# Segment sums of the GNN kernel: gathers paced by the tensor engine's walk from a planned table, with deeper one-hot and distance buffers

A Trainium2 kernel in raw Bass, reviewed for correctness before it was run.

## The reference

~~~python
import numpy as np
import jax
import jax.numpy as jnp
def _softmax(x, axis=-1):
    return jax.nn.softmax(x, axis=axis)
def _gelu(x):
    return jax.nn.gelu(x, approximate=True)
def _silu(x):
    return jax.nn.silu(x)
def _sigmoid(x):
    return jax.nn.sigmoid(x)
def _layernorm(x, axis=-1, eps=1e-05):
    m = jnp.mean(x, axis=axis, keepdims=True)
    v = jnp.var(x, axis=axis, keepdims=True)
    return (x - m) / jnp.sqrt(v + eps)
def _scatter_add(tgt, idx, src, axis=0):
    return tgt.at[idx].add(src)
def _segment_sum(src, seg, n):
    return jax.ops.segment_sum(src, seg, n)
kernel_name = 'mk_gnn_preln_d4_gnn_r32_21708d'
def setup_inputs(seed: int=0):
    np.random.seed(seed)
    _w = jnp.asarray
    def _rec_inputs():
        import jax
        import jax.numpy as jnp
        _gk = jax.random.key(seed)
        x = -0.0005121 + 1.001 * jax.random.normal(jax.random.fold_in(_gk, 1), (50000, 64), jnp.float32)
        src = jax.random.randint(jax.random.fold_in(_gk, 2), (50000,), 0, 50000, jnp.int32)
        dst = jnp.minimum((50000 * jax.random.uniform(jax.random.fold_in(_gk, 3), (50000,)) ** 2.0).astype(jnp.int32), 49999)
        _o = jnp.argsort(dst, stable=True)
        src = src[_o]
        dst = dst[_o]
        edge_attr_64 = -5.3897e-05 + 0.999841 * jax.random.normal(jax.random.fold_in(_gk, 12), (50000, 64), jnp.float32)
        edge_type_64 = jax.random.randint(jax.random.fold_in(_gk, 14), (50000,), 0, 64, jnp.int32)
        return (x, src, dst, edge_attr_64, edge_type_64)
    x, src, dst, edge_attr_64, edge_type_64 = _rec_inputs()
    def _L0_gnn_setup():
        import jax, jax.numpy as jnp
        import numpy as np
        N_NODES = 50000
        N_EDGES = 12500
        DIM = 64
        HEADS = 4
        BN_EPS = 1e-05
        def glorot(key, shape, fan_in, fan_out):
            std = np.sqrt(6.0 / (fan_in + fan_out))
            return jax.random.uniform(key, shape, jnp.float32, -std, std)
        def segment_softmax(a, seg, num_segments):
            m = jax.ops.segment_max(a, seg, num_segments=num_segments)
            e = jnp.exp(a - m[seg])
            s = jax.ops.segment_sum(e, seg, num_segments=num_segments)
            return e / (s[seg] + 1e-16)
        key = jax.random.key(seed)
        ks = jax.random.split(key, 6)
        x = jax.random.normal(ks[0], (N_NODES, DIM), jnp.float32)
        edge_attr = jax.random.normal(ks[1], (N_EDGES, DIM), jnp.float32)
        edge_index = jax.random.randint(ks[2], (2, N_EDGES), 0, N_NODES, jnp.int64)
        W = glorot(ks[3], (2 * DIM, HEADS * DIM), 2 * DIM, HEADS * DIM)
        att = glorot(ks[4], (1, HEADS, 2 * DIM), 2 * DIM, 1)
        bias = jnp.zeros((DIM,), jnp.float32)
        bn_gamma = jnp.ones((HEADS,), jnp.float32)
        bn_beta = jnp.zeros((HEADS,), jnp.float32)
        return {'x': x, 'edge_attr': edge_attr, 'W': W, 'att': att, 'bias': bias, 'bn_gamma': bn_gamma, 'bn_beta': bn_beta, 'edge_index': edge_index}
    _L0_gnn_all = _L0_gnn_setup()
    _L0_gnn_in = {k: v for k, v in _L0_gnn_all.items() if k in ('W', 'att', 'bias', 'bn_gamma', 'bn_beta')}
    del _L0_gnn_all
    def _L1_gnn_setup():
        import jax, jax.numpy as jnp
        import numpy as np
        N_NODES = 50000
        N_EDGES = 25000
        D_FEAT = 64
        key = jax.random.key(seed)
        k1, k2, k3 = jax.random.split(key, 3)
        xs = jax.random.normal(k1, (N_NODES, D_FEAT), dtype=jnp.float32)
        src = jax.random.randint(k2, (N_EDGES,), 0, N_NODES, dtype=jnp.int32)
        dst = jax.random.randint(k3, (N_EDGES,), 0, N_NODES, dtype=jnp.int32)
        return {'xs': xs, 'src': src, 'dst': dst}
    _L1_gnn_all = _L1_gnn_setup()
    _L1_gnn_in = {k: v for k, v in _L1_gnn_all.items() if k in ()}
    del _L1_gnn_all
    def _L2_gnn_setup():
        import jax, jax.numpy as jnp
        import numpy as np
        N_NODES = 3125
        N_EDGES = 1250000
        EMBED_DIM = 64
        N_RELATIONS = 64
        key = jax.random.key(seed)
        k1, k2, k3, k4, k5, k6 = jax.random.split(key, 6)
        entity_emb = jax.random.normal(k1, (N_NODES, EMBED_DIM), dtype=jnp.float32)
        heads = jax.random.randint(k2, (N_EDGES,), 0, N_NODES)
        rels = jax.random.randint(k3, (N_EDGES,), 0, N_RELATIONS)
        tails = jax.random.randint(k4, (N_EDGES,), 0, N_NODES)
        rel_embed = 0.01 * jax.random.normal(k5, (N_RELATIONS, EMBED_DIM), dtype=jnp.float32)
        limit = float(np.sqrt(6.0 / (EMBED_DIM + EMBED_DIM)))
        W = jax.random.uniform(k6, (EMBED_DIM, EMBED_DIM), dtype=jnp.float32, minval=-limit, maxval=limit)
        return {'entity_emb': entity_emb, 'heads': heads, 'rels': rels, 'tails': tails, 'rel_embed': rel_embed, 'W': W}
    _L2_gnn_all = _L2_gnn_setup()
    _L2_gnn_in = {k: v for k, v in _L2_gnn_all.items() if k in ('rel_embed', 'W')}
    del _L2_gnn_all
    def _L3_gnn_setup():
        import jax, jax.numpy as jnp
        import numpy as np
        N_NODES = 3125
        N_EDGES = 50000
        IN_FEATS = 64
        OUT_FEATS = 64
        K_HOPS = 2
        key = jax.random.key(seed)
        k1, k2, k3, k4, k5, k6, k7 = jax.random.split(key, 7)
        feat = jax.random.normal(k1, (N_NODES, IN_FEATS), dtype=jnp.float32)
        src = jax.random.randint(k2, (N_EDGES,), 0, N_NODES, dtype=jnp.int64)
        dst = jax.random.randint(k3, (N_EDGES,), 0, N_NODES, dtype=jnp.int64)
        s = 1.0 / np.sqrt(IN_FEATS)
        W = jax.random.uniform(k4, (OUT_FEATS, IN_FEATS), jnp.float32, -s, s)
        b = jax.random.uniform(k5, (OUT_FEATS,), jnp.float32, -s, s)
        Wr = jax.random.uniform(k6, (OUT_FEATS, IN_FEATS), jnp.float32, -s, s)
        br = jax.random.uniform(k7, (OUT_FEATS,), jnp.float32, -s, s)
        return {'feat': feat, 'W': W, 'b': b, 'Wr': Wr, 'br': br, 'src': src, 'dst': dst}
    _L3_gnn_all = _L3_gnn_setup()
    _L3_gnn_in = {k: v for k, v in _L3_gnn_all.items() if k in ('W', 'b', 'Wr', 'br')}
    del _L3_gnn_all
    return {'x': x, 'src': src, 'dst': dst, 'edge_attr_64': edge_attr_64, 'edge_type_64': edge_type_64, 'L0_gnn_W': _L0_gnn_in['W'], 'L0_gnn_att': _L0_gnn_in['att'], 'L0_gnn_bias': _L0_gnn_in['bias'], 'L0_gnn_bn_gamma': _L0_gnn_in['bn_gamma'], 'L0_gnn_bn_beta': _L0_gnn_in['bn_beta'], 'L2_gnn_rel_embed': _L2_gnn_in['rel_embed'], 'L2_gnn_W': _L2_gnn_in['W'], 'L3_gnn_W': _L3_gnn_in['W'], 'L3_gnn_b': _L3_gnn_in['b'], 'L3_gnn_Wr': _L3_gnn_in['Wr'], 'L3_gnn_br': _L3_gnn_in['br']}
def reference(x, src, dst, edge_attr_64, edge_type_64, L0_gnn_W, L0_gnn_att, L0_gnn_bias, L0_gnn_bn_gamma, L0_gnn_bn_beta, L2_gnn_rel_embed, L2_gnn_W, L3_gnn_W, L3_gnn_b, L3_gnn_Wr, L3_gnn_br):
    import jax
    import jax.numpy as jnp
    def _L0_gnn_ref(x, edge_attr, W, att, bias, bn_gamma, bn_beta, edge_index):
        import jax, jax.numpy as jnp
        import numpy as np
        N_NODES = 50000
        N_EDGES = 12500
        DIM = 64
        HEADS = 4
        BN_EPS = 1e-05
        def glorot(key, shape, fan_in, fan_out):
            std = np.sqrt(6.0 / (fan_in + fan_out))
            return jax.random.uniform(key, shape, jnp.float32, -std, std)
        def segment_softmax(a, seg, num_segments):
            m = jax.ops.segment_max(a, seg, num_segments=num_segments)
            e = jnp.exp(a - m[seg])
            s = jax.ops.segment_sum(e, seg, num_segments=num_segments)
            return e / (s[seg] + 1e-16)
        act = jax.nn.softplus
        i, j = (edge_index[0], edge_index[1])
        x_i = x[i]
        x_j = x[j]
        out_i = act(jnp.concatenate([x_i, edge_attr], -1) @ W).reshape(-1, HEADS, DIM)
        out_j = act(jnp.concatenate([x_j, edge_attr], -1) @ W).reshape(-1, HEADS, DIM)
        alpha = act((jnp.concatenate([out_i, out_j], -1) * att).sum(-1))
        mu = alpha.mean(0)
        var = alpha.var(0)
        alpha = (alpha - mu) * jax.lax.rsqrt(var + BN_EPS) * bn_gamma + bn_beta
        alpha = act(alpha)
        alpha = segment_softmax(alpha, i, N_NODES)
        msg = out_j * alpha[:, :, None]
        aggr = jax.ops.segment_sum(msg, i, num_segments=N_NODES)
        out = aggr.mean(1) + bias
        return out
    def _L1_gnn_ref(xs, src, dst):
        import jax, jax.numpy as jnp
        import numpy as np
        N_NODES = 50000
        N_EDGES = 25000
        D_FEAT = 64
        gathered = xs[src]
        sums = jax.ops.segment_sum(gathered, dst, num_segments=N_NODES)
        counts = jax.ops.segment_sum(jnp.ones((src.shape[0],), dtype=xs.dtype), dst, num_segments=N_NODES)
        return sums / jnp.maximum(counts, 1.0)[:, None]
    def _L2_gnn_ref(entity_emb, heads, rels, tails, rel_embed, W):
        import jax, jax.numpy as jnp
        import numpy as np
        N_NODES = 3125
        N_EDGES = 1250000
        EMBED_DIM = 64
        N_RELATIONS = 64
        n, D = entity_emb.shape
        e_h = entity_emb[heads]
        e_t = entity_emb[tails]
        e_r = rel_embed[rels]
        gate = jnp.tanh(e_h + e_r)
        score = jnp.sum(e_t * gate, axis=-1)
        score = score - jax.lax.stop_gradient(jnp.max(score))
        exp_s = jnp.exp(score)
        s_sum = jax.ops.segment_sum(exp_s, heads, num_segments=n)
        attn = exp_s / (s_sum[heads] + 1e-10)
        agg = jax.ops.segment_sum(attn[:, None] * e_t, heads, num_segments=n)
        out = (entity_emb + agg) @ W.T
        return jax.nn.leaky_relu(out, negative_slope=0.2)
    def _L3_gnn_ref(feat, W, b, Wr, br, src, dst):
        import jax, jax.numpy as jnp
        import numpy as np
        N_NODES = 3125
        N_EDGES = 50000
        IN_FEATS = 64
        OUT_FEATS = 64
        K_HOPS = 2
        n = feat.shape[0]
        deg = jax.ops.segment_sum(jnp.ones_like(dst, dtype=feat.dtype), dst, num_segments=n)
        inv_sqrt = jnp.where(deg > 0, deg, 1.0) ** (-0.5)
        h = feat
        for _ in range(K_HOPS):
            h = h * inv_sqrt[:, None]
            msg = h[src]
            h = jax.ops.segment_sum(msg, dst, num_segments=n)
            h = h * inv_sqrt[:, None]
        out = h @ W.T + b
        out = out + feat @ Wr.T + br
        return out
    edge_index = jnp.stack([src, dst])
    h = jnp.maximum(_layernorm(x, axis=-1), 0.0)
    x = x + _L0_gnn_ref(h, edge_attr_64, L0_gnn_W, L0_gnn_att, L0_gnn_bias, L0_gnn_bn_gamma, L0_gnn_bn_beta, edge_index)
    h = jnp.maximum(_layernorm(x, axis=-1), 0.0)
    x = x + _L1_gnn_ref(h, src, dst)
    h = jnp.maximum(_layernorm(x, axis=-1), 0.0)
    x = x + _L2_gnn_ref(h, src, edge_type_64, dst, L2_gnn_rel_embed, L2_gnn_W)
    h = jnp.maximum(_layernorm(x, axis=-1), 0.0)
    x = x + _L3_gnn_ref(h, L3_gnn_W, L3_gnn_b, L3_gnn_Wr, L3_gnn_br, src, dst)
    return x
_drawn_inputs = setup_inputs
def setup_inputs(seed=0):
    import zlib
    import numpy as np
    out = dict(_drawn_inputs(seed))
    spreads = {'L0_gnn_bias': (0.0, 0.1), 'L0_gnn_bn_gamma': (1.0, 0.6), 'L0_gnn_bn_beta': (0.0, 2.0)}
    factors = {'L2_gnn_rel_embed': 45.608}
    for name, (base, spread) in spreads.items():
        noise = np.random.default_rng([zlib.crc32(name.encode()), seed]).standard_normal(out[name].shape)
        drawn = base * np.exp(spread * noise) if base else spread * noise
        out[name] = jnp.asarray(drawn.astype(out[name].dtype))
    for name, factor in factors.items():
        out[name] = (out[name] * factor).astype(out[name].dtype)
    return out
~~~

## The kernel before

This version passed the check below.

Parts that the change does not touch are left out, as marked.

~~~python
import concourse.bass as bass
from concourse import mybir
from contextlib import ExitStack
P = 128
D = 64
N = 50000
TILES = 392
NPAD = TILES * P
K = 4
CHUNK = K * P
CHUNKS = TILES // K
LAST_REAL = N - (CHUNKS - 1) * CHUNK
NS = {"first": 5, "l0": 5, "l2": 6}
OS = 6
GS = 4
LAG = 2
ROWS = 8
NCHUNKS = TILES // ROWS
SORT_N = 1 << 16
SORT_F = SORT_N // P
HEADS = 4
SPLIT = 32384
NEG_TOP = 0xFFFF - 0x80
POS_OFF = SPLIT - 0x80
BIG = 1e30
CLAMP = 30.0
LOG_TOP = 40.0
LN_EPS = 1e-5
SEGS = 32
SEG_LEN = NPAD // SEGS
STEPS = 2 * TILES
GROUPS = STEPS // 4
REGS = 20
RING = 16
WIDE = D + 1
ROOT_GUESS = float(0x1FBD1DF5)
EDGE, SRC, DST = range(3)
fp32 = mybir.dt.float32
bf16 = mybir.dt.bfloat16
i32 = mybir.dt.int32
u32 = mybir.dt.uint32
ALU = mybir.AluOpType
ACT = mybir.ActivationFunctionType
AX = mybir.AxisListType.X
def gnn_kernel(nc, x, rec, src, dst, ident, w0, att, bias0, gamma, beta, samehead,
               rel, w2, w3, b3, br3, out):
    ctx = ExitStack()
    def dram(name, shape, dt=fp32):
        return nc.dram_tensor(name, shape, dt, kind="Internal").ap()
# ... lines 50 to 64 left out
    with ctx:
        def sb_in(c, name, shape, dt=fp32):
            return c.enter_context(nc.sbuf_tensor("sb_" + name, shape, dt))
        def ps_in(c, name, shape):
            return c.enter_context(nc.psum_tensor("ps_" + name, shape, fp32))
        def sem_in(c, name):
            return nc.alloc_semaphore(name=name)
        def sb(name, shape, dt=fp32):
            return sb_in(ctx, name, shape, dt)
        def sem(name):
            return ctx.enter_context(nc.semaphore(name))
        by_src = sb("by_src", [P, SORT_F, 3], i32)
        by_dst = sb("by_dst", [P, SORT_F], i32)
        type_of = sb("type_of", [P, TILES])
        inv_cnt = sb("inv_cnt", [P, TILES])
        inv_root = sb("inv_root", [P, TILES])
        near_key = [sb(f"near_key{a}", [P, STEPS]) for a in range(2)]
        step_table = [sb(f"step_table{a}", [1, GROUPS // 2 * REGS], i32) for a in range(2)]
        chunk_end = [sb(f"chunk_end{a}", [1, 64], i32) for a in range(2)]
        lane = sb("lane", [P, P])
        eye = sb("eye", [P, P])
        pid = sb("pid", [P, 1])
        minus_half = sb("minus_half", [P, ROWS])
        ready = sem("ready")
        node_stack = ExitStack()
        node = [sb_in(node_stack, f"node{a}", [P, SORT_F + 2]) for a in range(2)]
        def await_in_loop(eng, semaphore, value):
            eng.wait_ge(semaphore, value)
            eng.sem_inc(ready, 1)
        def fresh(m, slots):
            return isinstance(m, int) and m < slots
        def pipeline(eng, count, parts, slots=2, peel_last=False):
            most = max(lag for _, lag in parts)
            low = (most + 2 * slots - 1) // slots * slots
# ... lines 99 to 135 left out
        def node_pass(kind, x_in, x_new, h_new):
# ... lines 137 to 139 left out
            with ExitStack() as c:
# ... lines 141 to 215 left out
                def _(pool):
# ... lines 217 to 219 left out
                    def norm_part(m, s, h, first):
# ... lines 221 to 227 left out
                        pool.tensor_tensor(norm[s][:, :, :], cent[s][:, :, :],
                                           rstd[s][:, :].rearrange("p (k o) -> p k o", o=1).to_broadcast([P, ROWS, D]),
                                           ALU.mult).then_inc(node_norm, 1)
                    def bias(m, s, h, first):
                        await_in_loop(pool, node_x, xbase + m + 1)
                        if not first:
# ... lines 234 to 294 left out
                def _(act):
# ... lines 296 to 300 left out
                    def slope(m, s, h, first):
# ... lines 302 to 304 left out
                        nc.scalar.activation(tmp[s % 2][:, :, :].rearrange("p k f -> p (k f)"), ps_z[s % 2][:, 0:ROWS * D], ACT.Copy,
                                             scale=0.2).then_inc(fs["zs"], 1)
                    def square(m, s, h, first):
                        act.wait_ge(node_cent, base + m + 1)
# ... lines 309 to 311 left out
                    def relu(m, s, h, first):
                        act.wait_ge(node_norm, base + m + 1)
                        if not first:
                            if kind == "l2":
                                act.wait_ge(fs["ht"], m + 1 - ns)
                            else:
                                act.wait_ge(node_h_out[s], h * 16 + hb[s])
                        nc.scalar.activation(hn[s][:, :, :], norm[s][:, :, :], ACT.Relu).then_inc(node_h, 1)
                    def turn_h(m, s, h, first):
                        act.wait_ge(fs["ht"], m + 1)
# ... lines 322 to 328 left out
                if kind == "l2":
                    @block.tensor
                    def _(pe):
# ... lines 332 to 348 left out
                        def turn_h(m, s, h, first):
# ... lines 350 to 355 left out
                            ins.then_inc(fs["ht"], 1)
                        def last(m, s, h, first):
                            await_in_loop(pe, fs["htc"], m + 1)
                            if not fresh(m, 2):
# ... lines 360 to 373 left out
        FS = 6
        FRONT = 50
# ... lines 376 to 396 left out
        def fetch(pool, lo, hi):
            for m in range(lo, hi):
                pool.wait_ge(held_in[m % FS], 16 * (m // FS + 1))
                for k in range(K):
                    pool.indirect_dma_start(held[m % FS][:, k, D:2 * D], None, h0,
                                            bass.IndirectOffsetOnAxis(far[:, m * K + k:m * K + k + 1], 0)).then_inc(held_got[m % FS], 16)
        with ExitStack() as c:
            c.enter_context(nc.cleanup_on_exit())
# ... lines 405 to 436 left out
            FIRST_CROSS = 10
            TURNS = 2 * (17 - FIRST_CROSS)
            @block.sync
            def _(sp):
                sp.dma_start(raw[0][:, :], src.rearrange("(p f) -> p f", p=P)).then_inc(loaded, 16)
                sp.dma_start(raw[1][:, :], dst.rearrange("(p f) -> p f", p=P)).then_inc(loaded, 16)
                sp.dma_start(eye[:, :], ident).then_inc(loaded, 16)
                sp.dma_start(far[:, :], dst[0:NPAD].rearrange("(p t) -> p t", p=P)).then_inc(far_in, 16)
                hold(sp, 0, FRONT)
# ... lines 446 to 452 left out
            def _(dve):
# ... lines 454 to 461 left out
                dve.wait_ge(far_in, 16)
                v.tensor_scalar(far_parts[0][:, :], far[:, :], 7, 7, ALU.logical_shift_right, ALU.bitwise_and).then_inc(far_made, 1)
                v.tensor_scalar(far_parts[1][:, :], far[:, :], 127, 3, ALU.bitwise_and, ALU.logical_shift_left).then_inc(far_made, 1)
                v.tensor_scalar(far_parts[2][:, :], far[:, :], 0x1FC00, None, ALU.bitwise_and).then_inc(far_made, 1)
# ... lines 466 to 470 left out
                v.tensor_copy(pid[:, :], pidi[:, :]).then_inc(signed, 1)
                v.tensor_scalar(signs_t[:, 0:1], pidi[:, :], 1, None, ALU.logical_shift_right).then_inc(signed, 1)
                dve.wait_ge(signed, 2)
                v.tensor_tensor(signs_t[:, 1:2], pidi[:, :], signs_t[:, 0:1], ALU.bitwise_xor).then_inc(signed, 1)
# ... lines 475 to 505 left out
                for a in range(2):
                    after(a)
                    flip(a, 0, 1, 1, 0)
                    flip(a, 0, 1, 1, 1)
                def stage(a, bit, last):
                    s, t = key[a][at[a]], key[a][1 - at[a]]
                    sv = s[:, :].rearrange("p (g two s) -> p g two s", two=2, s=1 << bit)
# ... lines 513 to 573 left out
                for a in range(2):
                    after(a)
                    v.scalar_tensor_tensor(node[a][:, 1:SORT_F + 1], high[a][:, :], float(POS_OFF), work[a][:, :],
                                           ALU.add, ALU.add).then_inc(decoded[a], 1)
                def rows(a, to, of):
                    link(a, v.tensor_scalar(high_part[a][:, :], of, 7, 7, ALU.logical_shift_right, ALU.bitwise_and))
                    link(a, v.tensor_scalar(low_part[a][:, :], of, 127, 3, ALU.bitwise_and, ALU.logical_shift_left))
# ... lines 581 to 597 left out
            FINALS = [(0, load_f[0], by_src[:, :, EDGE], 2), (0, row_key, by_src[:, :, SRC], 2),
# ... lines 599 to 651 left out
                act.wait_ge(flags_out, 16)
        with ExitStack() as c:
            c.enter_context(nc.cleanup_on_exit())
            HALF = STEPS // 2
            step_i = sb_in(c, "step_i", [P, STEPS], i32)
            step_no = sb_in(c, "step_no", [P, STEPS])
            lane_i = sb_in(c, "lane_i", [P, P], i32)
            tile_i = sb_in(c, "tile_i", [P, 4], i32)
            tile_no = sb_in(c, "tile_no", [P, 4])
            last_i = [sb_in(c, f"last_i{a}", [P, 4], i32) for a in range(2)]
            last = [sb_in(c, f"last{a}", [P, 4]) for a in range(2)]
            bound = sb_in(c, "bound", [P, 1])
            past = [sb_in(c, f"past{a}", [P, STEPS]) for a in range(2)]
            edge_tile = [sb_in(c, f"edge_tile{a}", [P, STEPS]) for a in range(2)]
            node_tile = [sb_in(c, f"node_tile{a}", [P, STEPS]) for a in range(2)]
            picked = [[sb_in(c, f"picked{a}{j}", [P, STEPS]) for j in range(4)] for a in range(2)]
            below_end = [sb_in(c, f"below_end{a}", [P, STEPS]) for a in range(2)]
            ends = [sb_in(c, f"ends{a}", [P, 1]) for a in range(2)]
            all_ones = sb_in(c, "all_ones", [P, P])
            ei = [sb_in(c, f"ei{a}", [1, STEPS], i32) for a in range(2)]
            ni = [sb_in(c, f"ni{a}", [1, STEPS], i32) for a in range(2)]
            slot_i = [sb_in(c, f"slot_i{a}", [1, STEPS], i32) for a in range(2)]
            part_i = [sb_in(c, f"part_i{a}", [1, GROUPS // 2], i32) for a in range(2)]
            full_i = [sb_in(c, f"full_i{a}", [1, GROUPS // 2], i32) for a in range(2)]
            ps_tile = [ps_in(c, f"p_tile{a}", [P, 2, 512]) for a in range(2)]
            ps_key = [ps_in(c, f"p_key{a}", [P, 2, 512]) for a in range(2)]
            p_made = sem_in(c, "p_made")
# ... lines 679 to 689 left out
            def _(pool):
                for a in range(2):
                    pool.memset(step_table[a][:, :], 0).then_inc(p_made, 1)
                pool.iota(tile_i[:, :], pattern=[[1, 4]], base=0, channel_multiplier=4).then_inc(p_made, 1)
                pool.iota(step_i[:, :], pattern=[[1, STEPS]], base=0, channel_multiplier=0).then_inc(p_made, 1)
                pool.iota(lane_i[:, :], pattern=[[1, P]], base=0, channel_multiplier=0).then_inc(p_made, 1)
                pool.memset(all_ones[:, :], 1.0).then_inc(p_made, 1)
# ... lines 697 to 703 left out
            def _(dve):
# ... lines 705 to 767 left out
                for a in sides:
                    after(a)
                    link(a, v.tensor_scalar(tables[a][:, :, 12:20], of_group(slot_i[a]), float(P), None, ALU.mult))
                    link(a, v.tensor_scalar(tables[a][:, :, 8], part_i[a][:, :], -1.0, float(TILES), ALU.mult, ALU.add))
                    link(a, v.tensor_scalar(tables[a][:, :, 9], full_i[a][:, :], -1.0, float(NCHUNKS), ALU.mult, ALU.add))
                for a in sides:
                    dve.wait_ge(p_key[a], 1)
                    for h in range(2):
                        link(a, v.scalar_tensor_tensor(near_key[a][:, (1 - h) * HALF:(2 - h) * HALF][:, ::-1],
                                                       node_tile[a][:, h * HALF:(h + 1) * HALF], float(P), ps_key[a][:, h, 0:HALF],
                                                       ALU.mult, ALU.subtract))
                for a in sides:
                    dve.wait_ge(p_turned[a], 1)
                    link(a, v.tensor_scalar(chunk_end[a][:, :], ps_tile[a][0:1, 0, 0:64], -1.0, float(STEPS), ALU.mult, ALU.add))
                for a in sides:
                    after(a)
            @block.tensor
            def _(pe):
                pe.wait_ge(p_made, 6)
                for a in range(2):
                    pe.wait_ge(p_past[a], 1)
                    for h in range(2):
                        ins = nc.tensor.matmul(ps_tile[a][:, h, 0:HALF], all_ones[:, :], past[a][:, h * HALF:(h + 1) * HALF],
                                               start=True, stop=True)
                    ins.then_inc(p_tile[a], 1)
                for a in range(2):
                    for j in range(4):
                        pe.wait_ge(p_picked[a], j + 1)
                        for h in range(2):
                            ins = nc.tensor.matmul(ps_key[a][:, h, 0:HALF], node[a][:, 1 + j * P:1 + (j + 1) * P],
                                                   picked[a][j][:, h * HALF:(h + 1) * HALF], start=(j == 0), stop=(j == 3))
                    ins.then_inc(p_key[a], 1)
                for a in range(2):
                    pe.wait_ge(p_ends[a], 1)
                    pe.wait_ge(p_taken[a], 1)
                    nc.tensor.transpose(ps_tile[a][0:1, 0, 0:P], ends[a][:, 0:1], eye[:, :]).then_inc(p_turned[a], 1)
        front_stack.close()
        node_stack.close()
        with ExitStack() as c:
            c.enter_context(nc.cleanup_on_exit())
            cat = [sb_in(c, f"cat{s}", [P, K, 3 * D + 2]) for s in range(GS)]
            ends_row = [sb_in(c, f"ends_row{s}", [P, 4, K], i32) for s in range(GS)]
            xsrc = sb_in(c, "xsrc", [P, CHUNK])
            xdst = [sb_in(c, f"xdst{s}", [P, CHUNK]) for s in range(GS)]
            expd = [sb_in(c, f"expd{q}", [P, K, HEADS * D]) for q in range(2)]
            logd = [sb_in(c, f"logd{q}", [P, K, HEADS * D]) for q in range(2)]
            soft = [sb_in(c, f"soft{s}", [P, K, HEADS * D]) for s in range(GS)]
            both = [sb_in(c, f"both{s}", [P, 2, K, HEADS * D]) for s in range(GS)]
# ... lines 816 to 843 left out
            def _(sp):
# ... lines 845 to 853 left out
                def store_row(m, s, h, first):
                    await_in_loop(sp, a_lrow, m + 1)
                    sp.dma_start(logits[:, bass.ds(m * CHUNK, CHUNK)].rearrange("h (k p) -> k h p", k=K), lrow[s][:, :]).then_inc(lg_out[s], 16)
                pipeline(sp, CHUNKS, [(store, 0), (store_row, 2)], GS)
                for s in range(GS):
# ... lines 859 to 861 left out
            def _(pool):
                for m in range(CHUNKS):
# ... lines 864 to 868 left out
                    for k in range(K):
                        pool.indirect_dma_start(cat[s].bitcast(i32)[:, k, D:3 * D + 2], None, rec2,
                                                bass.IndirectOffsetOnAxis(by_src[:, m * K + k, EDGE:EDGE + 1], 0)).then_inc(rec_in[s], 16)
                    for k in range(K):
                        pool.indirect_dma_start(cat[s][:, k, 0:D], None, h0,
                                                bass.IndirectOffsetOnAxis(by_src[:, m * K + k, SRC:SRC + 1], 0)).then_inc(rec_in[s], 16)
            @block.tensor
            def _(pe):
# ... lines 877 to 896 left out
                def logit(m, s, h, first):
                    await_in_loop(pe, a_alpha, m + 1)
                    if not fresh(m, 1):
                        await_in_loop(pe, a_lrow, m)
                    nc.tensor.transpose(ps_logit[:, :], alpha[s % 2][:, :], eye[:, :]).then_inc(a_logit, 1)
                pipeline(pe, CHUNKS, [(project(0), 1), (turn(0), 0), (project(1), 2), (turn(1), 1), (logit, 4)], GS)
            @block.scalar
            def _(act):
# ... lines 905 to 910 left out
                def exp_log(q):
                    def part(m, s, h, first):
# ... lines 913 to 917 left out
                        if not fresh(m, 1):
                            act.wait_ge(a_soft[q], m)
                        nc.scalar.activation(logd[q][:, :, :], expd[q][:, :, :], ACT.Ln, bias=1.0).then_inc(a_log[q], 1)
                    return part
                def keep(m, s, h, first):
# ... lines 923 to 925 left out
                    nc.scalar.copy(by_src[:, bass.ds(m * K, K), DST], ends_row[s][:, 2, :])
                    nc.scalar.copy(type_of[:, bass.ds(m * K, K)], ends_of[:, :, 3 * D + 1]).then_inc(a_kept, 1)
                def logit_row(m, s, h, first):
                    act.wait_ge(a_logit, m + 1)
# ... lines 930 to 934 left out
            def _(dve):
                def side(m, s, h, first):
                    dve.wait_ge(a_turned[1], m + 1)
                    if not first:
# ... lines 939 to 955 left out
                def logit_of(m, s, h, first):
# ... lines 957 to 960 left out
                    v.tensor_reduce(alpha[s % 2][:, :], both[s][:, :, :, :].rearrange("p q k (h f) -> p (k h) q f", h=HEADS),
                                    mybir.AxisListType.XY, ALU.add).then_inc(a_alpha, 1)
                def rows(m, s, h, first):
                    dve.wait_ge(rec_in[s], h * (32 * K) + 32 * K)
# ... lines 965 to 967 left out
                    r = ends_row[s]
                    v.tensor_scalar(r[:, 0, :], of, 7, 7, ALU.logical_shift_right, ALU.bitwise_and).then_inc(a_rows, 1)
                    v.tensor_scalar(r[:, 1, :], of, 127, 3, ALU.bitwise_and, ALU.logical_shift_left).then_inc(a_rows, 1)
                    dve.wait_ge(a_rows, m * 5 + 2)
                    v.tensor_tensor(r[:, 0, :], r[:, 0, :], r[:, 1, :], ALU.bitwise_or).then_inc(a_rows, 1)
                    v.tensor_scalar(r[:, 3, :], of, 0x1FC00, None, ALU.bitwise_and).then_inc(a_rows, 1)
                    dve.wait_ge(a_rows, m * 5 + 4)
                    v.tensor_tensor(r[:, 2, :], r[:, 0, :], r[:, 3, :], ALU.bitwise_or).then_inc(a_rows, 1)
# ... lines 976 to 981 left out
        with ExitStack() as c:
            c.enter_context(nc.cleanup_on_exit())
            QUARTER = TILES // 4
# ... lines 985 to 1015 left out
            PADS = N - (SEGS - 1) * SEG_LEN
# ... lines 1017 to 1042 left out
            def _(pe):
# ... lines 1044 to 1052 left out
                for n in range(4):
                    pe.wait_ge(m_to_pe, 2 * n + 3)
                    nc.tensor.transpose(ps_r[:, 0:P], col[:, 8:9], eye[:, :])
                    nc.tensor.transpose(ps_r[:, P:2 * P], col[:, 9:10], eye[:, :]).then_inc(m_from_pe, 1)
                    pe.wait_ge(m_to_pe, 2 * n + 4)
                    nc.tensor.matmul(ps_b[:, n:n + 1], row[:, 3, :], one[:, :], start=True, stop=True).then_inc(m_from_pe, 1)
# ... lines 1059 to 1084 left out
            def _(dve):
# ... lines 1086 to 1147 left out
                to_act()
                scan(s2, cont, s3, ALU.add, 2, False)
                op(v.tensor_scalar(s1[:, :], contn[:, :], -1.0, 1.0, ALU.mult, ALU.add))
                op(v.tensor_tensor(s1[:, :], s1[:, :], s2[:, :], ALU.mult))
                scan(s4, contn, s1, ALU.add, 3, True)
                op(v.tensor_scalar(s4[:, :], s4[:, :], 1e-16, None, ALU.add))
                op(v.reciprocal(s2[:, :], s4[:, :]))
                op(v.scalar_tensor_tensor(z[:, :], s3[:, :], 1.0 / HEADS, s2[:, :], ALU.mult, ALU.mult))
                dve.sem_inc(m_done, 1)
        def sum_by(side, name, table=None, kept=None):
            width = D if name in ("msg", "hop0", "hop1") else WIDE
            normed = name in ("msg", "mean")
            HB = 4
            XS = 4
            LANDS = LAG + 2
            with ExitStack() as c:
                c.enter_context(nc.cleanup_on_exit())
                rows = sb_in(c, f"rows_{name}", [P, TILES, WIDE]) if kept is None else kept
                dist = [sb_in(c, f"dist_{name}{s}", [P, 4, P]) for s in range(2)]
                hot = [sb_in(c, f"hot_{name}{s}", [P, 4, P]) for s in range(HB)]
                blank = sb_in(c, f"blank_{name}", [P, 4 * P])
                ob = [sb_in(c, f"ob_{name}{s}", [P, ROWS, D]) for s in range(XS)]
                if name == "msg":
                    SJ = 3
                    sj = [sb_in(c, f"sj{s}", [P, K, HEADS, D]) for s in range(SJ)]
                    pair = [sb_in(c, f"pair{u}", [P, K, 2, D]) for u in range(2)]
                    bias_b = sb_in(c, "bias_b", [P, D])
                    s_sj = [sem_in(c, f"s_sj{s}") for s in range(SJ)]
                    s_bias = sem_in(c, "s_bias")
                    s_share = sem_in(c, "s_share")
                    s_pair = sem_in(c, "s_pair")
                    s_empty = sem_in(c, "s_empty")
                ring = ps_in(c, f"ring_{name}", [P, RING, P])
                s_blank = sem_in(c, f"{name}_blank")
                s_in = [sem_in(c, f"{name}_in{s}") for s in range(LANDS)]
                s_landed = sem_in(c, f"{name}_landed")
                s_dist = sem_in(c, f"{name}_dist")
                s_hot = sem_in(c, f"{name}_hot")
                s_step = sem_in(c, f"{name}_step")
                s_clear = sem_in(c, f"{name}_clear")
                s_ob = sem_in(c, f"{name}_ob")
                s_ob_out = [sem_in(c, f"{name}_ob_out{s}") for s in range(XS)]
                if name in ("mean", "att", "hop1"):
                    x_in = [sb_in(c, f"x_in_{name}{s}", [P, ROWS, D]) for s in range(XS)]
                if name == "msg":
                    x_in = ob
                if name in ("msg", "mean", "att", "hop1"):
                    s_x_in = [sem_in(c, f"x_in_{name}{s}") for s in range(XS)]
                if name == "att":
                    edge = sb_in(c, "y_edge", [P, 1])
                    top = sb_in(c, "y_top", [P, 2])
                    top_row = sb_in(c, "y_top_row", [1, 4])
# ... lines 1200 to 1232 left out
                def _(pool):
# ... lines 1234 to 1240 left out
                    if name == "msg":
                        def load_rows(n):
                            pool.dma_start(sj[n % SJ][:, :, :, :].rearrange("p k h f -> p (k h f)"), sp_j[CHUNKS - 1 - n]).then_inc(s_sj[n % SJ], 16)
                        for n in range(SJ):
                            load_rows(n)
                        for n in range(CHUNKS + 2):
# ... lines 1247 to 1252 left out
                            if 0 <= n - 1 < CHUNKS:
# ... lines 1254 to 1257 left out
                                pool.tensor_tensor(pair[o % 2][:, :, :, :], sj[o % SJ][:, :, 0:2, :], sj[o % SJ][:, :, 2:4, :],
                                                   ALU.add).then_inc(s_pair, 1)
                            if 0 <= n - 2 < CHUNKS:
                                o = n - 2
                                m = CHUNKS - 1 - o
                                pool.wait_ge(s_pair, o + 1)
                                pool.tensor_tensor(rows[:, m * K:(m + 1) * K, 0:D], pair[o % 2][:, :, 0, :], pair[o % 2][:, :, 1, :],
                                                   ALU.add).then_inc(s_landed, K)
                            if 0 <= n - 1 and n - 1 + SJ < CHUNKS:
                                pool.wait_ge(s_pair, n)
                                load_rows(n - 1 + SJ)
                        return
                    def landed(n):
                        pool.wait_ge(s_in[n % LANDS], 16 * (n // LANDS + 1))
                        pool.sem_inc(s_landed, 1)
                    for n in range(TILES):
                        t = TILES - 1 - n
                        pool.indirect_dma_start(rows[:, t, 0:D], None, table,
                                                bass.IndirectOffsetOnAxis(by_dst[:, t:t + 1], 0)).then_inc(s_in[n % LANDS], 16)
                        if n >= LAG:
                            landed(n - LAG)
                    for n in range(TILES - LAG, TILES):
                        landed(n)
                @block.scalar
                def _(act):
                    def apart(g, s, h, first):
                        if not fresh(g, 2):
                            act.wait_ge(s_hot, g - 1)
                        for k in range(4):
                            ins = nc.scalar.activation(dist[s % 2][:, k, :], lane[:, :], ACT.Abs, bias=near_key[side][:, bass.ds(g * 4 + k, 1)])
                        ins.then_inc(s_dist, 1)
                    def match(g, s, h, first):
                        act.wait_ge(s_dist, g + 1)
                        if not first:
                            act.wait_ge(s_step, g * 4 + 4 - 4 * HB)
                        nc.scalar.activation(hot[s][:, :, :], dist[s % 2][:, :, :], ACT.Relu, bias=1.0, scale=-1.0).then_inc(s_hot, 1)
                    if name == "att":
                        act.wait_ge(s_most, 1)
                        nc.scalar.activation(top_row[:, 1:2], top_row[:, 0:1], ACT.Exp).then_inc(s_power, 1)
                    pipeline(act, GROUPS, [(match, 1), (apart, 0)], HB)
                    if name == "mean":
                        act.wait_ge(s_h, NCHUNKS)
                        nc.scalar.activation(inv_root[:, :], inv_cnt[:, :], ACT.Sqrt).then_inc(s_root, 1)
                @block.tensor
                def _(pe):
                    pe.wait_ge(s_blank, 2 if name == "mean" else 1)
                    for b in range(RING // 4):
                        ins = nc.tensor.matmul(ring[:, 4 * b:4 * b + 4, :].rearrange("p a f -> p (a f)"), blank[:, 0:P], blank[:, :],
                                               start=True, stop=True)
                    ins.then_inc(s_empty if name == "msg" else s_clear, 2)
                    if name == "att":
                        pe.wait_ge(s_top, 2)
                        nc.tensor.transpose(ps_top[0:1, 0:P], top[:, 1:2], eye[:, :]).then_inc(s_row, 1)
                        pe.wait_ge(s_edge, 2)
                        pe.wait_ge(s_power, 1)
                        nc.tensor.matmul(ps_top[:, 256:257], ones_row[:, :], top_row[:, 1:2], start=True, stop=True).then_inc(s_row, 1)
                    flat = rows[:, :, :].rearrange("p t f -> p (t f)")
                    slots = ring[:, :, :].rearrange("p a f -> p (a f)")
                    def read(g, lo, hi):
                        _, at = nc.values_load_multi_w_load_instructions(
                            step_table[side][0:1, bass.ds(g * REGS + lo, hi - lo)], engines=(mybir.EngineType.PE,), min_val=0,
                            max_val=TILES * WIDE, skip_runtime_bounds_check_because="the plan bounds each entry")
                        return at
                    def step(g, s, h, first):
                        at = read(g, 0, 12)
                        to = read(g, 12, 20)
                        if kept is None:
                            await_in_loop(pe, s_landed, nc.s_assert_within(at[8], 1, TILES))
                        await_in_loop(pe, s_clear, nc.s_assert_within(at[9], 1, NCHUNKS))
                        await_in_loop(pe, s_hot, g * 2 + 2)
                        for k in range(8):
                            of = nc.s_assert_within(at[k], 0, (TILES - 1) * WIDE, skip_runtime_bounds_check_because="a tile's place")
                            slot = nc.s_assert_within(to[k], 0, (RING - 1) * P, skip_runtime_bounds_check_because="a slot's place")
                            nc.tensor.matmul(slots[:, bass.ds(slot, width)], hot[2 * s + k // 4][:, k % 4, :], flat[:, bass.ds(of, width)],
                                             start=False, stop=False, skip_group_check=True).then_inc(s_step, 1)
                    pipeline(pe, GROUPS // 2, [(step, 0)], HB // 2)
                @block.vector
                def _(dve):
                    v.memset(blank[:, :], 0.0).then_inc(s_blank, 1)
                    ends = {}
                    def complete(m):
                        if m % 4 == 3 or m == NCHUNKS - 1:
                            _, four = nc.values_load_multi_w_load_instructions(
                                chunk_end[side][0:1, m - m % 4:m - m % 4 + 4], engines=(mybir.EngineType.DVE,), min_val=0, max_val=STEPS,
                                skip_runtime_bounds_check_because="a count of steps")
                            ends.update({m - m % 4 + i: e for i, e in enumerate(four)})
                        await_in_loop(dve, s_step, nc.s_assert_within(ends[m], 1, STEPS))
                    def sums(m):
                        return ring[:, m % 2 * ROWS:(m % 2 + 1) * ROWS, :]
# ... lines 1347 to 1531 left out
                def _(sp):
# ... lines 1533 to 1536 left out
                    def load(n):
                        if n >= XS:
                            await_in_loop(sp, s_ob, (n - XS + 1) * ROWS)
                            if name == "msg":
                                await_in_loop(sp, s_h, n - XS + 1)
                                await_in_loop(sp, s_ob_out[n % XS], 16 * (n // XS))
                        sp.dma_start(flat_of(x_in[n % XS]), rows_of({"msg": x, "mean": x1, "att": h2, "hop1": x3}[name], NCHUNKS - 1 - n)).then_inc(s_x_in[n % XS], 16)
                    if name != "hop0":
                        for n in range(XS):
                            load(n)
                    for n in range(NCHUNKS):
                        m = NCHUNKS - 1 - n
                        s = n % XS
                        await_in_loop(sp, s_ob, (n + 1) * ROWS)
                        sp.dma_start(rows_of({"msg": x1, "mean": x2, "att": y2, "hop0": hop0, "hop1": out}[name], m), flat_of(ob[s])).then_inc(s_ob_out[s], 16)
                        if name in ("mean", "att", "hop1") and n + XS < NCHUNKS:
                            load(n + XS)
                        if normed and (n % 2 or n == NCHUNKS - 1):
                            for o in range(n - n % 2, n + 1):
                                await_in_loop(sp, s_h, o + 1)
                                sp.dma_start(rows_of({"msg": h1, "mean": h2}[name], NCHUNKS - 1 - o), flat_of(hn[o % XS])).then_inc(s_h_out[o % XS], 16)
                                if name == "msg" and o + XS < NCHUNKS:
                                    load(o + XS)
# ... lines 1560 to 1569 left out
        with ExitStack() as c:
            c.enter_context(nc.cleanup_on_exit())
            HS = 6
# ... lines 1573 to 1580 left out
            LANDS = LAG + 2
# ... lines 1582 to 1596 left out
            def _(sp):
                sp.dma_start(rel_sb[:, :], rel).then_inc(b_rel, 16)
                def load(m, s, h, first):
                    if not first:
                        await_in_loop(sp, b_hot, m + 1 - HS)
                    sp.dma_start(ty[s][:, :], types_row.rearrange("t p -> (t p)")[bass.ds(m * CHUNK, CHUNK)].rearrange("(o e) -> o e", o=1).to_broadcast([D, CHUNK])).then_inc(b_ty[s], 16)
                pipeline(sp, CHUNKS, [(load, 0)], HS)
            @block.gpsimd
            def _(pool):
# ... lines 1606 to 1609 left out
                for m in range(CHUNKS):
                    if m >= HS:
                        pool.wait_ge(b_pre, m + 1 - HS)
                    for end, of in ((hs[m % HS], SRC), (kept, DST)):
                        for t in range(m * K, (m + 1) * K):
                            pool.indirect_dma_start(end[:, t % K if of == SRC else t, 0:D], None, h2,
                                                    bass.IndirectOffsetOnAxis(by_src[:, t, of:of + 1], 0)).then_inc(b_in[n % LANDS], 16)
                            if n >= LAG:
                                landed(n - LAG)
# ... lines 1619 to 1637 left out
            def _(dve):
                def types(m, s, h, first):
                    dve.wait_ge(b_ty[s], h * 16 + 16)
                    if not fresh(m, 2):
                        dve.wait_ge(b_pre, m - 1)
                    v.tensor_scalar(hot[s % 2][:, :], ty[s][:, :], pid[0:D, 0:1], None, ALU.is_equal).then_inc(b_hot, 1)
                def gated(m, s, h, first):
                    dve.wait_ge(b_gate, m + 1)
# ... lines 1646 to 1649 left out
                    dve.wait_ge(b_prod, m + 1)
                    v.tensor_reduce(scores[:, bass.ds(m * K, K)], prod[s % 2][:, :, :], AX, ALU.add).then_inc(b_score, 1)
                def weigh(m, s, h, first):
                    dve.wait_ge(b_power, m + 1)
# ... lines 1654 to 1656 left out
                pipeline(dve, CHUNKS, [(types, 0), (gated, 1), (weigh, 2)], HS)
                dve.wait_ge(b_row, CHUNKS)
            @block.scalar
            def _(act):
# ... lines 1661 to 1665 left out
                def power(m, s, h, first):
                    act.wait_ge(b_score, m + 1)
                    nc.scalar.activation(kept[:, bass.ds(m * K, K), D], scores[:, bass.ds(m * K, K)], ACT.Exp).then_inc(b_power, 1)
                pipeline(act, CHUNKS, [(tanh, 0), (power, 1)], HS)
        sum_by(0, "att", kept=kept)
# ... lines 1671 to 1674 left out
def _layouts(a):
# ... lines 1676 to 1694 left out
    return {
# ... lines 1696 to 1698 left out
        "gamma": np.tile(np.asarray(a["L0_gnn_bn_gamma"]), SEGS)[:, None],
        "beta": np.tile(np.asarray(a["L0_gnn_bn_beta"]), SEGS)[:, None],
# ... lines 1701 to 1704 left out
def kernel(**inputs):
# ... lines 1706 to 1711 left out
    for name, a in _layouts(inputs).items():
        a = _np.ascontiguousarray(a)
        arrays[f"in_{name}_dram"] = a
        args.append(nc.dram_tensor(f"in_{name}_dram", a.shape, _mybir.dt.from_np(a.dtype), kind="ExternalInput").ap())
    out = nc.dram_tensor("out_dram", (NPAD, D), _mybir.dt.float32, kind="ExternalOutput").ap()
# ... lines 1717 to 1720 left out
~~~

## The change

In the three destination-side sums ("mean", "hop0", "hop1") GpSimd should no longer issue all 392 row gathers as fast as it can. It should stay a bounded distance ahead of the tensor engine's walk over the steps. The planning phase derives a small integer table `pace` from the step at which every fourth edge tile ends, PE counts started groups in `s_walk`, and GpSimd waits on that count once per four tiles. The same sums get eight one-hot buffers and four distance buffers, so ScalarE can run further ahead of the matmuls.

~~~diff
--- before.py
+++ after.py
@@ -31,8 +31,9 @@
 STEPS = 2 * TILES
 GROUPS = STEPS // 4
 REGS = 20
 RING = 16
+PACE = 3
 WIDE = D + 1
 ROOT_GUESS = float(0x1FBD1DF5)
 EDGE, SRC, DST = range(3)
 fp32 = mybir.dt.float32
@@ -80,8 +81,9 @@
         inv_root = sb("inv_root", [P, TILES])
         near_key = [sb(f"near_key{a}", [P, STEPS]) for a in range(2)]
         step_table = [sb(f"step_table{a}", [1, GROUPS // 2 * REGS], i32) for a in range(2)]
         chunk_end = [sb(f"chunk_end{a}", [1, 64], i32) for a in range(2)]
+        pace = sb("pace", [1, P], i32)
         lane = sb("lane", [P, P])
         eye = sb("eye", [P, P])
         pid = sb("pid", [P, 1])
         minus_half = sb("minus_half", [P, ROWS])
@@ -660,8 +662,9 @@
             tile_no = sb_in(c, "tile_no", [P, 4])
             last_i = [sb_in(c, f"last_i{a}", [P, 4], i32) for a in range(2)]
             last = [sb_in(c, f"last{a}", [P, 4]) for a in range(2)]
             bound = sb_in(c, "bound", [P, 1])
+            pace_parts = [sb_in(c, f"pace_part{n}", [1, P], i32) for n in range(2)]
             past = [sb_in(c, f"past{a}", [P, STEPS]) for a in range(2)]
             edge_tile = [sb_in(c, f"edge_tile{a}", [P, STEPS]) for a in range(2)]
             node_tile = [sb_in(c, f"node_tile{a}", [P, STEPS]) for a in range(2)]
             picked = [[sb_in(c, f"picked{a}{j}", [P, STEPS]) for j in range(4)] for a in range(2)]
@@ -778,8 +781,13 @@
                                                        ALU.mult, ALU.subtract))
                 for a in sides:
                     dve.wait_ge(p_turned[a], 1)
                     link(a, v.tensor_scalar(chunk_end[a][:, :], ps_tile[a][0:1, 0, 0:64], -1.0, float(STEPS), ALU.mult, ALU.add))
+                link(1, v.tensor_scalar(pace_parts[0][:, :], ps_tile[1][0:1, 1, 0:P], -1.0, float(STEPS - 1), ALU.mult, ALU.add))
+                after(1)
+                link(1, v.tensor_scalar(pace_parts[1][:, :], pace_parts[0][:, :], 3, None, ALU.logical_shift_right))
+                after(1)
+                link(1, v.tensor_scalar(pace[:, :], pace_parts[1][:, :], 1.0, 1.0, ALU.mult, ALU.add))
                 for a in sides:
                     after(a)
             @block.tensor
             def _(pe):
@@ -799,8 +807,10 @@
                     ins.then_inc(p_key[a], 1)
                 for a in range(2):
                     pe.wait_ge(p_ends[a], 1)
                     pe.wait_ge(p_taken[a], 1)
+                    if a == 1:
+                        nc.tensor.transpose(ps_tile[a][0:1, 1, 0:P], last[a][:, 3:4], eye[:, :])
                     nc.tensor.transpose(ps_tile[a][0:1, 0, 0:P], ends[a][:, 0:1], eye[:, :]).then_inc(p_turned[a], 1)
         front_stack.close()
         node_stack.close()
         with ExitStack() as c:
@@ -1156,15 +1166,16 @@
                 dve.sem_inc(m_done, 1)
         def sum_by(side, name, table=None, kept=None):
             width = D if name in ("msg", "hop0", "hop1") else WIDE
             normed = name in ("msg", "mean")
-            HB = 4
+            HB = 8 if name in ("mean", "hop0", "hop1") else 4
+            DS = HB // 2
             XS = 4
             LANDS = LAG + 2
             with ExitStack() as c:
                 c.enter_context(nc.cleanup_on_exit())
                 rows = sb_in(c, f"rows_{name}", [P, TILES, WIDE]) if kept is None else kept
-                dist = [sb_in(c, f"dist_{name}{s}", [P, 4, P]) for s in range(2)]
+                dist = [sb_in(c, f"dist_{name}{s}", [P, 4, P]) for s in range(DS)]
                 hot = [sb_in(c, f"hot_{name}{s}", [P, 4, P]) for s in range(HB)]
                 blank = sb_in(c, f"blank_{name}", [P, 4 * P])
                 ob = [sb_in(c, f"ob_{name}{s}", [P, ROWS, D]) for s in range(XS)]
                 if name == "msg":
@@ -1183,8 +1194,9 @@
                 s_landed = sem_in(c, f"{name}_landed")
                 s_dist = sem_in(c, f"{name}_dist")
                 s_hot = sem_in(c, f"{name}_hot")
                 s_step = sem_in(c, f"{name}_step")
+                s_walk = sem_in(c, f"{name}_walk")
                 s_clear = sem_in(c, f"{name}_clear")
                 s_ob = sem_in(c, f"{name}_ob")
                 s_ob_out = [sem_in(c, f"{name}_ob_out{s}") for s in range(XS)]
                 if name in ("mean", "att", "hop1"):
@@ -1269,10 +1281,19 @@
                         return
                     def landed(n):
                         pool.wait_ge(s_in[n % LANDS], 16 * (n // LANDS + 1))
                         pool.sem_inc(s_landed, 1)
+                    four = {}
                     for n in range(TILES):
                         t = TILES - 1 - n
+                        below = t // 4 + PACE - 1
+                        if t % 4 == 3 and below < CHUNKS - 1:
+                            if below // 4 not in four:
+                                _, now = nc.values_load_multi_w_load_instructions(
+                                    pace[0:1, below // 4 * 4:below // 4 * 4 + 4], engines=(mybir.EngineType.Pool,), min_val=0,
+                                    max_val=STEPS, skip_runtime_bounds_check_because="a count of groups")
+                                four = {below // 4: now}
+                            await_in_loop(pool, s_walk, nc.s_assert_within(four[below // 4][below % 4], 1, STEPS // 8 + 1))
                         pool.indirect_dma_start(rows[:, t, 0:D], None, table,
                                                 bass.IndirectOffsetOnAxis(by_dst[:, t:t + 1], 0)).then_inc(s_in[n % LANDS], 16)
                         if n >= LAG:
                             landed(n - LAG)
@@ -1280,22 +1301,22 @@
                         landed(n)
                 @block.scalar
                 def _(act):
                     def apart(g, s, h, first):
-                        if not fresh(g, 2):
-                            act.wait_ge(s_hot, g - 1)
+                        if not fresh(g, DS):
+                            act.wait_ge(s_hot, g + 1 - DS)
                         for k in range(4):
-                            ins = nc.scalar.activation(dist[s % 2][:, k, :], lane[:, :], ACT.Abs, bias=near_key[side][:, bass.ds(g * 4 + k, 1)])
+                            ins = nc.scalar.activation(dist[s % DS][:, k, :], lane[:, :], ACT.Abs, bias=near_key[side][:, bass.ds(g * 4 + k, 1)])
                         ins.then_inc(s_dist, 1)
                     def match(g, s, h, first):
                         act.wait_ge(s_dist, g + 1)
                         if not first:
                             act.wait_ge(s_step, g * 4 + 4 - 4 * HB)
-                        nc.scalar.activation(hot[s][:, :, :], dist[s % 2][:, :, :], ACT.Relu, bias=1.0, scale=-1.0).then_inc(s_hot, 1)
+                        nc.scalar.activation(hot[s][:, :, :], dist[s % DS][:, :, :], ACT.Relu, bias=1.0, scale=-1.0).then_inc(s_hot, 1)
                     if name == "att":
                         act.wait_ge(s_most, 1)
                         nc.scalar.activation(top_row[:, 1:2], top_row[:, 0:1], ACT.Exp).then_inc(s_power, 1)
-                    pipeline(act, GROUPS, [(match, 1), (apart, 0)], HB)
+                    pipeline(act, GROUPS, [(match, DS - 1), (apart, 0)], HB)
                     if name == "mean":
                         act.wait_ge(s_h, NCHUNKS)
                         nc.scalar.activation(inv_root[:, :], inv_cnt[:, :], ACT.Sqrt).then_inc(s_root, 1)
                 @block.tensor
@@ -1310,8 +1331,9 @@
                         nc.tensor.transpose(ps_top[0:1, 0:P], top[:, 1:2], eye[:, :]).then_inc(s_row, 1)
                         pe.wait_ge(s_edge, 2)
                         pe.wait_ge(s_power, 1)
                         nc.tensor.matmul(ps_top[:, 256:257], ones_row[:, :], top_row[:, 1:2], start=True, stop=True).then_inc(s_row, 1)
+                    pe.sem_inc(s_walk, 1)
                     flat = rows[:, :, :].rearrange("p t f -> p (t f)")
                     slots = ring[:, :, :].rearrange("p a f -> p (a f)")
                     def read(g, lo, hi):
                         _, at = nc.values_load_multi_w_load_instructions(
@@ -1324,8 +1346,9 @@
                         if kept is None:
                             await_in_loop(pe, s_landed, nc.s_assert_within(at[8], 1, TILES))
                         await_in_loop(pe, s_clear, nc.s_assert_within(at[9], 1, NCHUNKS))
                         await_in_loop(pe, s_hot, g * 2 + 2)
+                        pe.sem_inc(s_walk, 1)
                         for k in range(8):
                             of = nc.s_assert_within(at[k], 0, (TILES - 1) * WIDE, skip_runtime_bounds_check_because="a tile's place")
                             slot = nc.s_assert_within(to[k], 0, (RING - 1) * P, skip_runtime_bounds_check_because="a slot's place")
                             nc.tensor.matmul(slots[:, bass.ds(slot, width)], hot[2 * s + k // 4][:, k % 4, :], flat[:, bass.ds(of, width)],
~~~

## The check

The check is the build for the chip, then a run in the instruction-level simulator with its race detector on. The run must end, and the outputs must be finite and agree with the reference within bounds. The ways it can end:

A. it passes
B. a data race: two accesses to the same memory (SBUF, PSUM or DRAM) that nothing orders, a PSUM bank conflict among them
C. a semaphore race: a wait that different increments can meet, or an increment or clear that is not ordered with a wait and can change what the wait sees
D. deadlock or hang: instructions wait on each other for ever, whether the build finds the cycle, the simulator stops, or the run times out
E. NaN or inf turns up in an output or on the way
F. wrong values: finite, but they differ from the reference by more than the check allows
G. a read of memory that was never written or still holds another tile's data, or an access out of bounds
H. the build refuses the kernel: no space, an operand or instruction that the hardware rules do not allow, or a check of the builder such as low-precision accumulation
I. the chip stops the program with an error

## The review, before the run

**Deadlock between Pool and PE (new cycle).** Pool now waits for PE, and PE already waits for Pool through `s_landed`.
- Before gathering tile t = 4u+3, Pool waits on `pace[u+2]`, which belongs to tile t+8.
- The entry is `((STEPS-1-last)>>3)+1`. With q the reversed step where tile t+8 is first used, the entry is q//8 + 1.
- `s_walk` is 1 before the loop and gains 1 per group, so the wait asks only that groups 0..q//8-1 have started.
- Those groups hold steps before q, so they use tiles t+9 and above and need at most 392-(t+9) landed tiles.
- At that point Pool has issued 391-t gathers and, with `LAG = 2`, has posted 389-t. The margin is six tiles.
- First gated case: t=379, below=96, 10 landed, at most 4 needed.
- PE's other waits, `s_clear` (DVE) and `s_hot` (ScalarE), show no dependence on later gathers.
- The largest wait is about 97 against a final `s_walk` of 99, so it is reachable and inside `s_assert_within(..., 1, STEPS // 8 + 1)`.

**Table contents.** `tile_i` is 4p+j, so `last[a][:, 3:4]` on partition p is tile 4p+3, which matches `below`. Side 1 is the destination side used by the gated sums. Entries 98 and 99 are loaded with group 24 but never used. They may be out of range, but that load skips its bounds check. Gated entries are tiles 11 to 387, all real edges, so q is not negative.

**Plan PSUM.** The new transpose writes bank 1 of `ps_tile[1]`, the old one bank 0. One `p_turned` increment on the later PE instruction covers both, as elsewhere in this kernel. Bank 1 held half of the tile counts. Its readers must be done by `p_ends` and `p_taken`, whose increments are not in the excerpt. `ends` appears to derive from both halves, so `p_ends` should cover DVE's read. If `p_taken` were counted per half, another reader of bank 1 could still be active. The Trainium skill's "PSUM — Partial Sum Buffer" page makes same-bank, same-quadrant overlap an error, so this needs the ordering.

**DVE chain.** The three `pace` operations are separated by `after(1)`, and the closing `after(a)` covers the last write. Pool reads `pace` in a later block, as PE already reads `step_table`. The int32 shift and PSUM-to-int32 forms have precedents.

**ScalarE buffers.** DS=4, HB=8. `apart(g)` waits `s_hot >= g+1-DS`, which is match(g-4), the last reader of `dist[g%4]`. With lag 3, trip i issues match(i-3) before apart(i), which needs only match(i-4), so there is no self-block. `s % DS` equals g % DS because 4 divides 8. For `hot`, `s_step >= 4g+4-32` is the end of group g-8. With HB=4 the formulas reduce to the old ones.

**PE buffers.** Slots are now 4, and `hot[2*s + k//4]` covers eight buffers with `s_hot >= 2g+2`. The remainders (98 mod 4, 196 mod 8) are of a kind `pipeline` already handles for `CHUNKS` with `GS` and `HS`. `low` is 16 for lag 3 and 8 slots, so every loop trip is past its first round.

**Semaphores.** `s_walk` is incremented only by PE, in program order. In "msg" and "att" nobody waits on it, which is harmless, as with `ready`.

**Space.** The deeper buffers add 12 KiB per partition and `pace` 512 B. For "mean" the visible buffers total roughly 182 to 186 KiB with four `hn` tiles. The skill's "SBUF — State Buffer" page gives about 208 KiB usable. Hidden normalisation buffers eat into the rest, but "msg" carries `sj` and `pair` instead of this growth, so the total looks comparable.

**Registers.** PE's loop body now reads 80 table values instead of 40. Earlier reads must already share registers, so liveness should hold.

**Numerics.** The order of matmuls and sums is unchanged.

Least trusted: the hidden meaning of `p_taken` for bank 1, and the SBUF total of "mean".

Chances: A 80%, B 4%, C 1%, D 5%, E 0.5%, F 1.5%, G 1%, H 6%, I 1%.

Forecast: A

## The result

The version passed the check. It also gave the right result on a Trainium2 chip.

## An earlier try

An earlier version of this change read memory that it had not written, or went out of bounds:

~~~text
RuntimeError: Attempt to read data for sbuf tensor sb_pace (id: 17) accessed memory that's partially uninitialized
~~~

From that version to this one:

~~~diff
--- before.py
+++ after.py
@@ -778,21 +778,21 @@
                     for h in range(2):
                         link(a, v.scalar_tensor_tensor(near_key[a][:, (1 - h) * HALF:(2 - h) * HALF][:, ::-1],
                                                        node_tile[a][:, h * HALF:(h + 1) * HALF], float(P), ps_key[a][:, h, 0:HALF],
                                                        ALU.mult, ALU.subtract))
                 for a in sides:
                     dve.wait_ge(p_turned[a], 1)
                     link(a, v.tensor_scalar(chunk_end[a][:, :], ps_tile[a][0:1, 0, 0:64], -1.0, float(STEPS), ALU.mult, ALU.add))
                 link(1, v.tensor_scalar(pace_parts[0][:, :], ps_tile[1][0:1, 1, 0:P], -1.0, float(STEPS - 1), ALU.mult, ALU.add))
                 after(1)
-                link(1, v.tensor_scalar(pace_parts[1][:, 0:CHUNKS], pace_parts[0][:, 0:CHUNKS], 3, None, ALU.logical_shift_right))
+                link(1, v.tensor_scalar(pace_parts[1][:, :], pace_parts[0][:, :], 3, None, ALU.logical_shift_right))
                 after(1)
-                link(1, v.tensor_scalar(pace[:, 0:CHUNKS], pace_parts[1][:, 0:CHUNKS], 1.0, 1.0, ALU.mult, ALU.add))
+                link(1, v.tensor_scalar(pace[:, :], pace_parts[1][:, :], 1.0, 1.0, ALU.mult, ALU.add))
                 for a in sides:
                     after(a)
             @block.tensor
             def _(pe):
                 pe.wait_ge(p_made, 6)
                 for a in range(2):
                     pe.wait_ge(p_past[a], 1)
                     for h in range(2):
                         ins = nc.tensor.matmul(ps_tile[a][:, h, 0:HALF], all_ones[:, :], past[a][:, h * HALF:(h + 1) * HALF],
~~~

## Which parts matter

Each of these was run through the same check:

- the change without its part at lines 1284 to 1293 (from `if not fresh(g, 2):`) of the kernel before: deadlocked ("DeadlockException: Deadlock detected! / simulate(): machine quiescent with 17 timeline(s) still parked — deadlock: /   core 0 I-13156: parked on SemWait { wait: SyncWait { sync_type: semaphore, id: 157, ant_name: Some("mean_walk"), wait_mode: sem_ge_reg, wait_value: None, wait_reg: Some("Pool_tmp_load_sb_pace_13139") }, receive_overhead_ns: 8 }")
- the change without its part at lines 1297 to 1328 (from `pipeline(act, GROUPS, [(match, 1), (apart, 0)], HB)`) of the kernel before: deadlocked ("DeadlockException: Deadlock detected! / simulate(): machine quiescent with 10 timeline(s) still parked — deadlock: /   core 0 I-13151: parked on SemWait { wait: SyncWait { sync_type: semaphore, id: 157, ant_name: Some("mean_walk"), wait_mode: sem_ge_reg, wait_value: None, wait_reg: Some("Pool_tmp_load_sb_pace_13134") }, receive_overhead_ns: 8 }")

## Why

**The new wait of Pool on PE.** PE does `pe.sem_inc(s_walk, 1)` before its loop and again in each `step`, after its waits. Pool waits before a gather with `await_in_loop(pool, s_walk, ...)`. PE in turn waits for Pool through `s_landed`, so the two can close a cycle unless Pool's demand stays behind what it has already posted.

- Before gathering t = 4u+3, Pool reads `pace[u+2]`, which belongs to tile t+8. The entry is q//8 + 1, where q is taken as the first step of the reversed walk that uses that tile. The lines that compute `last` are left out.
- `s_walk` starts at 1, so the wait asks only that groups 0 to q//8-1 have passed their waits. They use tiles t+9 and above and need at most 383-t landings.
- Pool has issued 391-t gathers and, with `LAG = 2`, has posted 389-t. Six are spare.

A `PACE` of 1 would demand up to 391-t landings with 389-t posted. Dropping only the increment before the loop would make the wait cover the group that contains q, whose eight steps may reach past the posted tiles. Both are not run.

No memory rests on this wait: `rows` has one place per tile, so it only throttles, and its failure mode is a hang.

The run without lines 1297 to 1328 shows that the wait is live. By its line numbers that range holds the `pipeline` edit and both `s_walk` increments. Without them nothing shown raises `mean_walk`, and Pool parks on it. The run mixes three edits, so it does not test the lag alone.

**ScalarE's distance buffers.** `pipeline(act, GROUPS, [(match, DS - 1), (apart, 0)], HB)` puts match(g-3) in trip g. With DS=4, `act.wait_ge(s_hot, g + 1 - DS)` in apart(g) needs match(g-4), which is issued in trip g-1.

The run without lines 1284 to 1293 keeps the lag of 3 but restores `act.wait_ge(s_hot, g - 1)`. Apart(2) in trip 2 then waits for match(0), which stands in trip 3 on the same engine. ScalarE blocks itself, PE gets no `s_hot`, and Pool parks on `mean_walk`. The printed line shows only Pool; the rest of the chain is read from the code. The lag of 3 needs the looser wait, and the looser wait needs the four buffers.

**One-hot buffers.** `act.wait_ge(s_step, g * 4 + 4 - 4 * HB)` with HB=8 is the end of group g-8, the last reader of that slot. PE's index `hot[2 * s + k // 4]` covers eight buffers because its slot count is `HB // 2`.

**Reading `pace`.** Pool loads four entries at a time. The first gated load, at t=379 with below=96, takes columns 96 to 99. The earlier try wrote `pace[:, 0:CHUNKS]`, which ends at column 97. Columns 98 and 99 fit the tool's message that `sb_pace` is "partially uninitialized". The code now writes `pace[:, :]`, and the table passes. The two extra values never reach a wait, since `below < CHUNKS - 1` excludes them, but they are still loaded. `chunk_end` already followed this pattern: all 64 columns are written and it is loaded in fours.

**Plan PSUM.** The extra transpose writes bank 1 of `ps_tile[1]` before the one that carries `p_turned`. The Trainium skill's "TensorE: Matmul & The Clock Gate" page says matmuls complete in program order, so one increment covers both. That earlier readers of bank 1 are done rests on `p_ends` and `p_taken`, whose increments are left out; the race detector raised nothing.

**Not settled.** No run shows whether the pacing saves time, and none shows which other values of `PACE` hold.

## On a chip

The simulator pass left a chip run open, and the version then gave the right result on a Trainium2 chip. The Trainium skill's "PSUM — Partial Sum Buffer" page says a sequencer-only increment can fire while earlier engine work is still in flight; by the code this is harmless for `s_walk`, which guards no memory. Nothing shown tells how the timing of the pacing compares between simulator and chip.

## The review in hindsight

The forecast was right. The deciding step was the count in the Pool and PE cycle, "Pool has issued 391-t gathers and, with `LAG = 2`, has posted 389-t. The margin is six tiles". The second was the ScalarE check, "which needs only match(i-4), so there is no self-block". The run with the old wait under the new lag deadlocks, as that check implies.

One gap is in the table check: "Entries 98 and 99 are loaded with group 24 but never used. They may be out of range, but that load skips its bounds check." This found the exact columns on which the earlier try fits its failure, but closed the point on value and use. The simulator refuses a load of unwritten bytes whether or not the value is used. In the lines shown, what closes it is that `pace[:, :]`, both `pace_parts` writes and the transpose `ps_tile[a][0:1, 1, 0:P]` all cover 128 columns, which the review did not state.

The two places it trusted least, bank 1 and the SBUF total, gave no trouble.

## What to carry to other kernels

When a producer is throttled by its consumer's progress, count what the producer has posted at the wait against what the consumer needs to reach the awaited value, including any increment given before the loop. When a software pipeline is deepened, check that a buffer-reuse wait on the engine's own work names work which that engine issues before the wait, and that it still covers the last reader of the buffer; a longer lag with the old wait deadlocked here. When a table is loaded in fixed groups, write it up to the end of the last group, since an entry that is loaded but never used must still be written.
